# A change to a kernel

A Trainium2 kernel in raw Bass. Each change is traced through the code before it is run; then its result is given, and at the end why.

## The inputs

From the reference program:

~~~python
kernel_name = 'mk_seq_preln_d1_jaxref_r4_826e3a'
_drawn_inputs = setup_inputs
def setup_inputs(seed: int=0):
    np.random.seed(seed)
    _w = jnp.asarray
    def _L0_attn_setup():
        import jax, jax.numpy as jnp
        import numpy as np
        import math
        B, N, E, D = (4, 2048, 256, 64)
        key = jax.random.key(seed)
        kx, kq, kk, kv, ko = jax.random.split(key, 5)
        x = jax.random.normal(kx, (B, N, E), dtype=jnp.float32)
        wq = jnp.sign(jax.random.normal(kq, (D, E), dtype=jnp.float32)) / math.sqrt(E)
        wk = jnp.sign(jax.random.normal(kk, (D, E), dtype=jnp.float32)) / math.sqrt(E)
        wv = jnp.sign(jax.random.normal(kv, (D, E), dtype=jnp.float32)) / math.sqrt(E)
        wo = jnp.sign(jax.random.normal(ko, (E, D), dtype=jnp.float32)) / math.sqrt(D)
        return {'x': x, 'wq': wq, 'wk': wk, 'wv': wv, 'wo': wo}
    _L0_attn_in = _L0_attn_setup()
    def _L0_ffn_setup():
        import jax, jax.numpy as jnp
        import numpy as np
        import math
        BETA = 0.9
        THRESHOLD = 1.0
        NUM_STEPS = 5
        ALPHA = 2.0
        @jax.custom_vjp
        def spike_fn(u):
            return (u > 0).astype(u.dtype)
        def _spike_fwd(u):
            return (spike_fn(u), u)
        def _spike_bwd(u, g):
            s = jnp.pi / 2.0 * ALPHA * u
            return (g * (ALPHA / 2.0) / (1.0 + s * s),)
        spike_fn.defvjp(_spike_fwd, _spike_bwd)
        key = jax.random.key(seed)
        k1, k2, k3 = jax.random.split(key, 3)
        n_embd = 256
        x = jax.random.normal(k1, (4, 512, n_embd), dtype=jnp.float32)
        W_fc = jax.random.normal(k2, (4 * n_embd, n_embd), dtype=jnp.float32) / math.sqrt(n_embd)
        W_proj = jax.random.normal(k3, (n_embd, 4 * n_embd), dtype=jnp.float32) / math.sqrt(4 * n_embd)
        return {'x': x, 'W_fc': W_fc, 'W_proj': W_proj}
    _L0_ffn_in = _L0_ffn_setup()
    _d = {'L0_attn_x': _L0_attn_in['x'], 'L0_attn_wq': _L0_attn_in['wq'], 'L0_attn_wk': _L0_attn_in['wk'], 'L0_attn_wv': _L0_attn_in['wv'], 'L0_attn_wo': _L0_attn_in['wo'], 'L0_ffn_W_fc': _L0_ffn_in['W_fc'], 'L0_ffn_W_proj': _L0_ffn_in['W_proj']}
    _x0 = _d['L0_attn_x']
    _d['L0_attn_x'] = jax.random.normal(jax.random.fold_in(jax.random.key(seed), 1), (8, 1024, 256), dtype=_x0.dtype)
    del _x0
    return _d
def setup_inputs(seed=0):
    import zlib
    import numpy as np
    out = dict(_drawn_inputs(seed))
    spreads = {}
    factors = {}
    for name, (base, spread) in spreads.items():
        noise = np.random.default_rng([zlib.crc32(name.encode()), seed]).standard_normal(out[name].shape)
        drawn = base * np.exp(spread * noise) if base else spread * noise
        out[name] = jnp.asarray(drawn.astype(out[name].dtype))
    for name, factor in factors.items():
        out[name] = (out[name] * factor).astype(out[name].dtype)
    return out
~~~

## The kernel

This version passes the check below. Parts that the changes do not touch are left out, as marked.

~~~python
import concourse.bass as bass
from concourse import mybir
from contextlib import ExitStack
import math
import numpy as np
BATCHES, SEQ, EMB, HEAD, HID = 8, 1024, 256, 64, 1024
P = 128
GROUP = 512
TILES = GROUP // P
GROUPS = BATCHES * SEQ // GROUP
PER_BATCH = SEQ // GROUP
EC = EMB // P
FC = HID // P
GE = TILES * EMB
RING = 4
EPS = 1e-5
ATT_SCALE = math.sqrt(3.0 / HEAD)
BETA, THRESHOLD, NUM_STEPS = 0.9, 1.0, 5
UNROLL = 4
FIRST = 1
LOOPS = (GROUPS - 3 - FIRST) // UNROLL
LAST = FIRST + UNROLL * LOOPS
def spike_counts(y):
    y, one = np.float32(y), np.float32(1.0)
    mem, count = np.float32(0.0), 0
    for _ in range(NUM_STEPS):
        reset = one if mem > np.float32(THRESHOLD) else np.float32(0.0)
        mem = np.float32(np.float32(np.float32(BETA) * mem) + y) - reset * np.float32(THRESHOLD)
        count += int(mem > np.float32(THRESHOLD))
    return count
def spike_thresholds():
    found = []
    for n in range(1, NUM_STEPS + 1):
        low, high = (int(np.float32(v).view(np.int32)) for v in (0.01, 4.0))
        while high - low > 1:
            mid = (low + high) // 2
            if spike_counts(np.int32(mid).view(np.float32)) >= n:
                high = mid
            else:
                low = mid
        found.append(float(np.int32(low).view(np.float32)))
    return found
def build(nc, x, w_kv, w_qq, w_o, w_up, w_down, out):
    f32, f32r = mybir.dt.float32, mybir.dt.float32r
    ACT, ALU = mybir.ActivationFunctionType, mybir.AluOpType
    THETA = spike_thresholds()
# ... lines 47 to 49 left out
    with ExitStack() as ctx:
        def sb(name, shape, dt=f32):
            return ctx.enter_context(nc.sbuf_tensor(name, shape, dt))
        def bank(name):
            return ctx.enter_context(nc.psum_tensor(name, [P, 512], f32))
        def sem(name):
            return ctx.enter_context(nc.semaphore(name))
        wkv_raw = sb("wkv_raw", [P, EC * 2 * HEAD])
        wqq_raw = sb("wqq_raw", [P, EC * 2 * HEAD])
        wo2 = sb("wo2", [P, EMB])
        wkv_h, wkv_l = (sb(f"wkv_{s}", [P, EC, 2 * HEAD], f32r) for s in "hl")
        wqq_h, wqq_l = (sb(f"wqq_{s}", [P, EC, 2 * HEAD], f32r) for s in "hl")
        wup_h, wup_l = (sb(f"wup_{s}", [P, EC, HID], f32r) for s in "hl")
        wdn_h, wdn_l = (sb(f"wdn_{s}", [P, FC, EMB], f32r) for s in "hl")
        ident = sb("ident", [P, P])
        averager = sb("averager", [P, P])
        xs = sb("xs", [P, RING, GE])
        x1 = sb("x1", [P, RING, GE])
        x2n = sb("x2n", [P, GE])
        xT_h, xT_l = (sb(f"xT_{s}", [P, 2, EC, GROUP], f32r) for s in "hl")
        x2T_h, x2T_l = (sb(f"x2T_{s}", [P, 2, EC, GROUP], f32r) for s in "hl")
        qT = sb("qT", [P, 2, GROUP], f32r)
        kvT = sb("kvT", [P, GROUP])
        kv_scaled = sb("kv_scaled", [P, GROUP])
# ... lines 74 to 77 left out
        eo_h, eo_l = (sb(f"eo_{s}", [P, EMB], f32r) for s in "hl")
        relu = sb("relu", [P, 2, GROUP])
        hid = sb("hid", [P, 4, GROUP])
        hid_h, hid_l = (sb(f"hid_{s}", [P, 2, FC, GROUP], f32r) for s in "hl")
        wup_raw = hid[:, :, :].rearrange("p s n -> p (s n)")
        wdn_raw = x1[:, 2:4, :].rearrange("p s n -> p (s n)")
# ... lines 84 to 96 left out
        def by_matmul(r, n):
            return isinstance(r, int) and n < 3
        def turn_banks(n):
            return (work_ps, hid_ps, y_ps)[n]
        def x_turned(r, n, k):
            if by_matmul(r, n):
                return turn_banks(n)[k][:, :]
            return x2n[:, k * GROUP:(k + 1) * GROUP]
        def turn2_banks(r, n):
            return {0: y_ps}.get(n, work_ps) if isinstance(r, int) else work_ps
        def q_bank(r, n):
            return {0: work_ps[1], 2: y_ps[1]}.get(n, work_ps[0]) if isinstance(r, int) else work_ps[0]
        def kv_bank(r, n):
            return {1: y_ps[0]}.get(n, kv_ps) if isinstance(r, int) else kv_ps
        last_banks = work_ps + hid_ps
        first_pair_loaded = sem("first_pair_loaded")
        x_block_loaded = sem("x_block_loaded")
        x_turn, first_x_turn = sem("x_turn"), sem("first_x_turn")
        x_loaded = [sem(f"x_loaded{n}") for n in range(RING)]
        x1_free = [sem(f"x1_free{n}") for n in range(RING)]
        w_loaded = {n: sem(f"w_loaded_{n}") for n in ("kv", "qq", "o", "up", "down")}
        ident_zero, ident_ready, half_ready = sem("ident_zero"), sem("ident_ready"), sem("half_ready")
        averager_ready, mean_done = sem("averager_ready"), sem("mean_done")
        wkv_centred, wqq_centred = sem("wkv_centred"), sem("wqq_centred")
        wkv_high, wkv_ready = sem("wkv_high"), sem("wkv_ready")
        wqq_high, wqq_ready = sem("wqq_high"), sem("wqq_ready")
        wup_high, wup_ready = sem("wup_high"), sem("wup_ready")
        wdn_high, wdn_ready = sem("wdn_high"), sem("wdn_ready")
        stats_done = [sem(f"stats{n}_done") for n in (1, 2)]
        moments_ready = [sem(f"moments{n}_ready") for n in (1, 2)]
        aggregated = [sem(f"moments{n}_aggregated") for n in (1, 2)]
        rstd_ready = [sem(f"rstd{n}_ready") for n in (1, 2)]
        x2n_ready, x2n_turned = sem("x2n_ready"), sem("x2n_turned")
        xT_high, xT_ready = sem("xT_high"), sem("xT_ready")
        x2T_high, x2T_ready = sem("x2T_high"), sem("x2T_ready")
        kvT_done, kvT_ready = sem("kvT_done"), sem("kvT_ready")
        kv_turned, kv_in_scale, kv_high, kv_ready = sem("kv_turned"), sem("kv_in_scale"), sem("kv_high"), sem("kv_ready")
        q_done, q_high, q_ready = sem("q_done"), sem("q_high"), sem("q_ready")
        energy_done, energy_out, energy_ready = sem("energy_done"), sem("energy_out"), sem("energy_ready")
        eo_done, eo_high, eo_ready = sem("eo_done"), sem("eo_high"), sem("eo_ready")
        att_done, x1_ready = sem("att_done"), sem("x1_ready")
        up_done, relu_done, hid_done = sem("up_done"), sem("relu_done"), sem("hid_done")
        hid_high, hid_ready = sem("hid_high"), sem("hid_ready")
        y_done, count_step, out_ready = sem("y_done"), sem("count_step"), sem("out_ready")
        last_y_done, last_step = sem("last_y_done"), sem("last_step")
        y_free = sem("y_free")
        def counted(r, first, per_round):
            assert first > 0 or isinstance(r, int), first
            return r * per_round + first
        def upto(r, n, per=1, plus=0):
            return counted(r, per * n + plus, per * UNROLL)
        def upto_batches(r, n):
            return counted(r, n // PER_BATCH, UNROLL // PER_BATCH)
        def upto_slot(r, n):
            return counted(r, 16 * (n // RING + 1), 16 * UNROLL // RING)
        BLOCK_LOADS = 16 * 4 * EC
        BY_MATMUL = 3
        def steps(eng, step):
            for i in range(0, FIRST):
                step(0, i)
            with eng.Fori(0, LOOPS) as r:
                for j in range(UNROLL):
                    step(r, FIRST + j)
            for i in range(LAST, GROUPS + 1):
                step(0, i)
        def there(r, n):
            return not isinstance(r, int) or 0 <= n < GROUPS
        def is_first(r, i):
            return isinstance(r, int) and i == 0
        def is_last(r, n):
            return isinstance(r, int) and n == GROUPS - 1
        def lane(r, n, which):
            return 1 if isinstance(r, int) and n == 1 else which
        def closes_batch(n):
            return n % PER_BATCH == PER_BATCH - 1
        block = ctx.enter_context(nc.Block())
        @block.sync
        def _(sp):
            def load(r, n):
                if there(r, n - RING):
                    sp.wait_ge(x1_ready, upto(r, n - RING + 1))
                sp.dma_start(xs[:, n % RING, :], x_d[r * UNROLL + n, :, :]).then_inc(x_loaded[n % RING], 16)
            def load_blocks(r, n):
                if not isinstance(r, int) or n > BY_MATMUL:
                    sp.wait_ge(x_turn, upto(r, n - BY_MATMUL))
                for i in range(4):
                    for k in range(EC):
                        dst = x_block[32 * i:32 * (i + 1), k * GROUP:(k + 1) * GROUP]
                        sp.dma_start(dst.rearrange("q (t b e) -> q t b e", t=TILES, b=4), x_blocks[r * UNROLL + n, i, k])\
                            .then_inc(x_block_loaded, 16)
            def store(r, n):
                sp.wait_ge(out_ready, upto(r, n + 1, 2))
                sp.dma_start(out_d[r * UNROLL + n, :, :], x1[:, n % RING, :]).then_inc(x1_free[n % RING], 16)
            def store_last(first, end):
                sp.wait_ge(last_step, end * (NUM_STEPS + 1))
                n, cols = GROUPS - 1, slice(first * EMB, end * EMB)
                sp.dma_start(out_d[n, :, cols], x1[:, n % RING, cols]).then_inc(x1_free[n % RING], 16)
            def step(r, i):
                if there(r, i + RING) and not (isinstance(r, int) and i < 0):
                    load_blocks(r, i + RING)
                if there(r, i + RING + 1):
                    load(r, i + RING + 1)
                if there(r, i - 1):
                    store(r, i - 1)
            sp.dma_start(wkv_raw[:, :], w_kv).then_inc(w_loaded["kv"], 16)
            for pair, loaded in enumerate((first_pair_loaded, x_loaded[0])):
                cols = slice(pair * GE // 2, (pair + 1) * GE // 2)
                sp.dma_start(xs[:, 0, cols], x_d[0, :, cols]).then_inc(loaded, 16)
            sp.dma_start(wqq_raw[:, :], w_qq).then_inc(w_loaded["qq"], 16)
            load(0, 1)
            sp.dma_start(wup_raw, w_up).then_inc(w_loaded["up"], 16)
            sp.dma_start(wdn_raw, w_down).then_inc(w_loaded["down"], 16)
            sp.dma_start(wo2[:, :], w_o).then_inc(w_loaded["o"], 16)
            load(0, 2)
            load(0, 3)
            load_blocks(0, 3)
            for i in range(-1, FIRST):
                step(0, i)
            loops = (GROUPS - RING - 1 - FIRST) // UNROLL
            with sp.Fori(0, loops) as r:
                for j in range(UNROLL):
                    step(r, FIRST + j)
            for i in range(FIRST + UNROLL * loops, GROUPS):
                step(0, i)
            store_last(0, 2)
            store_last(2, 3)
            store_last(3, 4)
            for n, s in enumerate(x1_free):
                sp.wait_ge(s, 16 * (GROUPS // RING + 1 + 2 * (n == (GROUPS - 1) % RING)))
        @block.gpsimd
        def _(pool):
            nc.gpsimd.memset(ident[:, :], 0.0).then_inc(ident_zero, 1)
# ... lines 229 to 234 left out
            def inverse_deviation(r, n, which):
                pool.wait_ge(moments_ready[which], upto(r, n + 1))
                b = lane(r, n, which)
                power = rstd2[:, :] if which else rstd1[:, n % RING, :]
                nc.gpsimd.tensor_tensor(power, ve[b][:, :], neg_half[:, :], ALU.pow)\
                    .then_inc(rstd_ready[which], 1)
            def low_half_of_weights(out_high, raw, high, low, ready, h):
                pool.wait_ge(out_high, h + 1)
                chunks = slice(h * high.shape[1] // 2, (h + 1) * high.shape[1] // 2)
                nc.gpsimd.tensor_tensor(low[:, chunks, :], raw.rearrange("p (k n) -> p k n", k=low.shape[1])[:, chunks, :],
                                        high[:, chunks, :].bitcast(f32), ALU.subtract).then_inc(ready, 1)
            def x_low_half(r, n):
                for k in range(EC):
                    pool.wait_ge(xT_high, upto(r, n, EC, k + 1))
                    last = nc.gpsimd.tensor_tensor(xT_l[:, n % 2, k, :], x_turned(r, n, k),
                                                   xT_h[:, n % 2, k, :].bitcast(f32), ALU.subtract)
                last.then_inc(xT_ready, 1)
            def low_half(r, i, c):
                pool.wait_ge(hid_high, upto(r, i, FC, c + 1))
                nc.gpsimd.tensor_tensor(hid_l[:, i % 2, c, :], hid[:, c % 4, :], hid_h[:, i % 2, c, :].bitcast(f32),
                                        ALU.subtract).then_inc(hid_ready, 1)
            def step(r, i):
                for c in range(FC):
                    if c == 1 and there(r, i + 3):
                        inverse_deviation(r, 2 if is_first(r, i) else i + 3, 0)
                    if c == 4 and there(r, i + 1):
                        inverse_deviation(r, i + 1, 1)
                    if c == 2 and there(r, i + 3) and not is_first(r, i):
                        x_low_half(r, i + 3)
                    if there(r, i):
                        low_half(r, i, c)
                if is_first(r, i):
                    inverse_deviation(r, 3, 0)
# ... lines 268 to 276 left out
        def _(act):
            def high_half_of_weights(centred, raw, high, out_high):
                act.wait_ge(centred, 1)
                nc.scalar.activation(high[:, :, :], raw, ACT.Copy).then_inc(out_high, 1)
            def half_of_columns(loaded, raw, high, out_high, h):
                act.wait_ge(loaded, 16)
                chunks = slice(h * high.shape[1] // 2, (h + 1) * high.shape[1] // 2)
                nc.scalar.activation(high[:, chunks, :], raw.rearrange("p (k n) -> p k n", k=high.shape[1])[:, chunks, :],
                                     ACT.Copy).then_inc(out_high, 1)
            def rectify(r, i, c):
                act.wait_ge(up_done, upto(r, i, FC, c + 1))
                if there(r, i - 1) or c > 1:
                    act.wait_ge(hid_done, upto(r, i, FC, c - 1))
                nc.scalar.activation(relu[:, c % 2, :], hid_ps[c % 2][:, :], ACT.Relu).then_inc(relu_done, 1)
            def square(r, i, c):
                act.wait_ge(relu_done, upto(r, i, FC, c + 1))
                if there(r, i - 1) or c > 3:
                    act.wait_ge(hid_ready, upto(r, i, FC, c - 3))
                nc.scalar.activation(hid[:, c % 4, :], relu[:, c % 2, :], ACT.Square).then_inc(hid_done, 1)
            def high_half(r, i, c):
                act.wait_ge(hid_done, upto(r, i, FC, c + 1))
                nc.scalar.activation(hid_h[:, i % 2, c, :], hid[:, c % 4, :], ACT.Copy).then_inc(hid_high, 1)
            def kvT_out(r, n):
                act.wait_ge(kvT_done, upto(r, n + 1))
                if there(r, n - 1):
                    act.wait_ge(kv_turned, upto(r, n))
                nc.scalar.activation(kvT[:, :], kv_bank(r, n)[:, :], ACT.Copy).then_inc(kvT_ready, 1)
            def kv_high_half(r, n):
                act.wait_ge(kv_in_scale, upto(r, n + 1))
                if there(r, n - 1):
                    act.wait_ge(energy_done, upto(r, n))
                src = kv_scaled[:, :].rearrange("p (a d) -> p a d", d=HEAD)
                dst = kv[:, :, :, 0, :].rearrange("p t s d -> p (t s) d")
                nc.scalar.activation(dst, src, ACT.Copy).then_inc(kv_high, 1)
            def q_high_half(r, n):
                act.wait_ge(q_done, upto(r, n + 1))
                if there(r, n - 2):
                    act.wait_ge(att_done, upto(r, n - 1))
                nc.scalar.activation(qT[:, n % 2, :], q_bank(r, n)[:, :], ACT.Copy).then_inc(q_high, 1)
            def energy_first_half(r, n):
                act.wait_ge(energy_done, upto(r, n + 1))
                if there(r, n - PER_BATCH):
                    act.wait_ge(energy_ready, upto_batches(r, n - 1))
                nc.scalar.activation(energy_half[:, :], e_ps[:, 0:HEAD], ACT.Copy, scale=ATT_SCALE)\
                    .then_inc(energy_out, 1)
            def eo_high_half(r, n):
                act.wait_ge(eo_done, upto_batches(r, n + 1))
                if there(r, n - 2):
                    act.wait_ge(att_done, upto(r, n - 1))
                nc.scalar.activation(eo_h[:, :], e_ps[:, 0:EMB], ACT.Copy).then_inc(eo_high, 1)
            def xT_high_half(r, n):
                if by_matmul(r, n):
                    act.wait_ge(first_x_turn, n + 1)
                else:
                    act.wait_ge(x_turn, upto(r, n + 1 - BY_MATMUL))
                if there(r, n - 2):
                    act.wait_ge(q_done, upto(r, n - 1))
                for k in range(EC):
                    nc.scalar.activation(xT_h[:, n % 2, k, :], x_turned(r, n, k), ACT.Copy).then_inc(xT_high, 1)
            def x2T_high_half(r, n):
                act.wait_ge(x2n_turned, upto(r, n + 1))
                if there(r, n - 2):
                    act.wait_ge(up_done, upto(r, n - 1, FC))
                for k in range(EC):
                    nc.scalar.activation(x2T_h[:, n % 2, k, :], turn2_banks(r, n)[k][:, :], ACT.Copy).then_inc(x2T_high, 1)
            def first_step():
                for c in range(FC):
# ... lines 344 to 360 left out
                kv_high_half(0, 3)
            def step(r, i):
                if is_first(r, i):
                    first_step()
                    return
                for c in range(FC):
                    if there(r, i):
                        rectify(r, i, c)
                        if c:
                            high_half(r, i, c - 1)
                        square(r, i, c)
                    if c == 0 and there(r, i + 2):
                        q_high_half(r, i + 2)
                    if there(r, i + 2) and closes_batch(i + 2):
                        if c == 1:
                            energy_first_half(r, i + 2)
                        if c == 2:
                            eo_high_half(r, i + 2)
                    if c == 1 and there(r, i + 3):
                        xT_high_half(r, i + 3)
                    if c == 6 and there(r, i + 3):
                        kvT_out(r, i + 3)
                    if c == 6 and there(r, i + 1):
                        x2T_high_half(r, i + 1)
                if there(r, i):
                    high_half(r, i, FC - 1)
                if there(r, i + 3):
                    kv_high_half(r, i + 3)
            high_half_of_weights(wkv_centred, wkv_raw[:, :], wkv_h, wkv_high)
            high_half_of_weights(wqq_centred, wqq_raw[:, :], wqq_h, wqq_high)
            xT_high_half(0, 0)
            xT_high_half(0, 1)
            kvT_out(0, 0)
            kv_high_half(0, 0)
            half_of_columns(w_loaded["up"], wup_raw, wup_h, wup_high, 0)
            q_high_half(0, 0)
            kvT_out(0, 1)
            kv_high_half(0, 1)
            half_of_columns(w_loaded["up"], wup_raw, wup_h, wup_high, 1)
            energy_first_half(0, PER_BATCH - 1)
            q_high_half(0, 1)
            eo_high_half(0, PER_BATCH - 1)
            half_of_columns(w_loaded["down"], wdn_raw, wdn_h, wdn_high, 0)
            half_of_columns(w_loaded["down"], wdn_raw, wdn_h, wdn_high, 1)
            x2T_high_half(0, 0)
            steps(act, step)
        @block.vector
        def _(dve):
            def as_f32(half):
                return half.bitcast(f32)
            nc.vector.memset(credit[:, 0:1], 0.0).then_inc(y_free, 2)
            for n, s in enumerate(x1_free):
                nc.vector.memset(credit[:, 1 + n:2 + n], 0.0).then_inc(s, 16)
            def low_half_of_weights(out_high, raw, high, low, ready):
                dve.wait_ge(out_high, 1)
                nc.vector.tensor_tensor(low[:, :, :], raw.rearrange("p (k n) -> p k n", k=low.shape[1]),
                                        as_f32(high[:, :, :]), ALU.subtract).then_inc(ready, 1)
            def centre_weights(loaded, raw, first, centred):
                dve.wait_ge(loaded, 16)
                dve.wait_ge(mean_done, first + 1)
                w = raw.rearrange("p (k n) -> p k n", k=EC)
                mean = (y_ps[0], e_ps)[first][:, 0:2 * HEAD].unsqueeze(1).broadcast_to([P, EC, 2 * HEAD])
                nc.vector.tensor_tensor(w, w, mean, ALU.subtract).then_inc(centred, 1)
            def kv_scale(r, n):
                dve.wait_ge(kv_turned, upto(r, n + 1))
                dve.wait_ge(rstd_ready[0], upto(r, n + 1))
                if there(r, n - 1):
                    dve.wait_ge(kv_ready, upto(r, n))
                by_token = rstd1[:, n % RING, :].unsqueeze(2).broadcast_to([P, TILES, 2 * HEAD])
                nc.vector.tensor_tensor(kv_scaled[:, :].rearrange("p (t d) -> p t d", t=TILES),
                                        kv_bank(r, n)[:, :].rearrange("p (t d) -> p t d", t=TILES),
                                        by_token, ALU.mult).then_inc(kv_in_scale, 1)
            def kv_low_half(r, n):
                dve.wait_ge(kv_high, upto(r, n + 1))
                src = kv_scaled[:, :].rearrange("p (a d) -> p a d", d=HEAD)
                high = kv[:, :, :, 0, :].rearrange("p t s d -> p (t s) d")
                low = kv[:, :, :, 1, :].rearrange("p t s d -> p (t s) d")
                nc.vector.tensor_tensor(low, src, as_f32(high), ALU.subtract).then_inc(kv_ready, 1)
            def moments(r, n, which):
                b = lane(r, n, which)
# ... lines 441 to 471 left out
            def residual(r, n):
                dve.wait_ge(att_done, upto(r, n + 1))
                dve.wait_ge(x1_free[n % RING], upto_slot(r, n))
                for t in range(TILES):
                    cols = slice(t * EMB, (t + 1) * EMB)
                    att = work_ps[t // 2][:, (t % 2) * EMB:(t % 2 + 1) * EMB]
                    last = nc.vector.scalar_tensor_tensor(x1[:, n % RING, cols], att, rstd1[:, n % RING, t:t + 1],
                                                          xs[:, n % RING, cols], ALU.mult, ALU.add)
                last.then_inc(x1_ready, 1)
                dve.wait_ge(x1_ready, upto(r, n + 1))
            def xT_low_half(r, n):
                for k in range(EC):
                    dve.wait_ge(xT_high, upto(r, n, EC, k + 1))
                    last = nc.vector.tensor_tensor(xT_l[:, n % 2, k, :], x_turned(r, n, k),
                                                   as_f32(xT_h[:, n % 2, k, :]), ALU.subtract)
                last.then_inc(xT_ready, 1)
            def x2T_low_half(r, n):
                for k in range(EC):
                    dve.wait_ge(x2T_high, upto(r, n, EC, k + 1))
                    last = nc.vector.tensor_tensor(x2T_l[:, n % 2, k, :], turn2_banks(r, n)[k][:, :],
                                                   as_f32(x2T_h[:, n % 2, k, :]), ALU.subtract)
                last.then_inc(x2T_ready, 1)
            def turn_blocks(r, n):
                dve.wait_ge(x_block_loaded, counted(r, BLOCK_LOADS * (n - BY_MATMUL + 1), BLOCK_LOADS * UNROLL))
                dve.wait_ge(x2n_turned, upto(r, n - 2))
                nc.vector.transpose(x2n[:, :], x_block[:, :]).then_inc(x_turn, 1)
            def q_low_half(r, n):
                dve.wait_ge(q_high, upto(r, n + 1))
                nc.vector.tensor_tensor(qT[HEAD:P, n % 2, :], q_bank(r, n)[HEAD:P, :],
                                        as_f32(qT[HEAD:P, n % 2, :]), ALU.subtract).then_inc(q_ready, 1)
            def energy_sum(r, n):
                dve.wait_ge(energy_out, upto_batches(r, n + 1))
                if there(r, n - PER_BATCH):
                    dve.wait_ge(eo_done, upto_batches(r, n - 1))
                for twice in range(2):
                    last = nc.vector.scalar_tensor_tensor(energy[:, twice, :], e_ps[:, HEAD:P], ATT_SCALE,
                                                          energy_half[:, :], ALU.mult, ALU.add)
                last.then_inc(energy_ready, 1)
            def eo_low_half(r, n):
                dve.wait_ge(eo_high, upto_batches(r, n + 1))
                nc.vector.tensor_tensor(eo_l[:, :], e_ps[:, 0:EMB], as_f32(eo_h[:, :]), ALU.subtract)\
                    .then_inc(eo_ready, 1)
            PAIR_OPS = 2 * (NUM_STEPS + 1)
            COUNTED = PAIR_OPS - 2
            def spikes(r, n, pair, ops):
                for o in ops:
                    level, a = o // 2, o % 2
                    y = y_ps[pair][:, a * EMB:(a + 1) * EMB]
                    acc = cnt[:, pair, a, :]
                    cols = slice((2 * pair + a) * EMB, (2 * pair + a + 1) * EMB)
                    if o == 0:
                        dve.wait_ge(y_done, upto(r, n, 2, pair + 1))
                        if pair:
                            dve.wait_ge(out_ready, upto(r, n, 2, 1))
                    if 2 <= o < PAIR_OPS - 1:
                        dve.wait_ge(count_step, upto(r, n, 2 * COUNTED, pair * COUNTED + o - 1))
                    if o == PAIR_OPS - 1:
                        dve.wait_ge(y_free, upto(r, n, 2, pair + 3))
                    if level == 0:
                        nc.vector.tensor_scalar(acc, y, THETA[0], None, ALU.is_gt).then_inc(count_step, 1)
                    elif level < NUM_STEPS:
                        nc.vector.scalar_tensor_tensor(acc, y, THETA[level], acc, ALU.is_gt, ALU.add)\
                            .then_inc(y_free if o == PAIR_OPS - 3 else count_step, 1)
                    else:
                        nc.vector.scalar_tensor_tensor(x1[:, n % RING, cols], acc, 1.0 / NUM_STEPS,
                                                       x1[:, n % RING, cols], ALU.mult, ALU.add)\
                            .then_inc(out_ready if o == PAIR_OPS - 1 else count_step, 1)
            def last_spikes(t):
# ... lines 540 to 550 left out
                nc.vector.scalar_tensor_tensor(mine, acc, 1.0 / NUM_STEPS, mine, ALU.mult, ALU.add)\
                    .then_inc(last_step, 1)
            def first_moments(r, n):
                if isinstance(r, int) and n == 0:
                    dve.wait_ge(first_pair_loaded, 16)
                else:
                    dve.wait_ge(x_loaded[n % RING], upto_slot(r, n))
                moments(r, n, 0)
# ... lines 559 to 570 left out
                first_moments(0, 3)
                kv_scale(0, 3)
                kv_low_half(0, 3)
            def step(r, i):
                if is_first(r, i):
                    first_step()
                    return
                if there(r, i + 3):
                    turn_blocks(r, i + 3)
                    first_moments(r, i + 3)
                if there(r, i + 2):
                    q_low_half(r, i + 2)
                if there(r, i + 2) and closes_batch(i + 2):
                    energy_sum(r, i + 2)
                if there(r, i + 2) and closes_batch(i + 2):
                    eo_low_half(r, i + 2)
                if there(r, i + 1):
                    residual(r, i + 1)
                    moments(r, i + 1, 1)
                if is_last(r, i - 1):
                    for t in range(TILES):
                        last_spikes(t)
                    return
                if there(r, i - 1):
                    spikes(r, i - 1, 0, range(0, PAIR_OPS // 2))
                if there(r, i + 1):
                    normalise(r, i + 1)
                if there(r, i - 1):
                    spikes(r, i - 1, 0, range(PAIR_OPS // 2, PAIR_OPS))
                if there(r, i + 1):
                    x2T_low_half(r, i + 1)
                if there(r, i + 3):
                    kv_scale(r, i + 3)
                    kv_low_half(r, i + 3)
                if there(r, i - 1):
                    spikes(r, i - 1, 1, range(PAIR_OPS))
            centre_weights(w_loaded["kv"], wkv_raw[:, :], 0, wkv_centred)
            centre_weights(w_loaded["qq"], wqq_raw[:, :], 1, wqq_centred)
            first_moments(0, 0)
            low_half_of_weights(wkv_high, wkv_raw[:, :], wkv_h, wkv_l, wkv_ready)
            xT_low_half(0, 0)
            low_half_of_weights(wqq_high, wqq_raw[:, :], wqq_h, wqq_l, wqq_ready)
            first_moments(0, 1)
            xT_low_half(0, 1)
            kv_scale(0, 0)
            kv_low_half(0, 0)
            q_low_half(0, 0)
            kv_scale(0, 1)
            kv_low_half(0, 1)
            energy_sum(0, PER_BATCH - 1)
            q_low_half(0, 1)
            eo_low_half(0, PER_BATCH - 1)
            residual(0, 0)
            moments(0, 0, 1)
            normalise(0, 0)
            x2T_low_half(0, 0)
            steps(dve, step)
        @block.tensor
        def _(pe):
            mm = nc.tensor.matmul
            pe.wait_ge(ident_ready, 1)
            def three(dst, a, b, start, stop):
                mm(dst, a[0], b[0], start=start, stop=False)
                mm(dst, a[0], b[1], start=False, stop=False)
                return mm(dst, a[1], b[0], start=False, stop=stop)
            def keep_warm(rounds, idle=y_ps[1]):
                with pe.Fori(0, rounds) as _:
                    for _ in range(UNROLL):
                        nc.tensor.transpose(idle[:, 0:P], ident[:, :], ident[:, :])
            def turn_first(r, n):
                if n == 2:
                    pe.wait_ge(x2T_ready, 1)
                for t in range(TILES):
                    if n:
                        pe.wait_ge(x_loaded[n], 16)
                    elif t % 2 == 0:
                        pe.wait_ge((first_pair_loaded, x_loaded[0])[t // 2], 16)
                    for k in range(EC):
                        at = t * EMB + k * P
                        last = nc.tensor.transpose(turn_banks(n)[k][:, t * P:(t + 1) * P], xs[:, n, at:at + P], ident[:, :])
                last.then_inc(first_x_turn, 1)
            def average_weights(loaded, raw, first):
                pe.wait_ge(loaded, 16)
                for k in range(EC):
                    last = mm((y_ps[0], e_ps)[first][:, 0:2 * HEAD], averager[:, :], raw[:, k * 2 * HEAD:(k + 1) * 2 * HEAD],
                              start=(k == 0), stop=(k == EC - 1))
                last.then_inc(mean_done, 1)
            def turn_second(r, n):
                for t in range(TILES):
                    if t % 2 == 0:
                        pe.wait_ge(x2n_ready, upto(r, n, 2, t // 2 + 1))
                    for k in range(EC):
                        at = t * EMB + k * P
                        last = nc.tensor.transpose(turn2_banks(r, n)[k][:, t * P:(t + 1) * P], x2n[:, at:at + P],
                                                   ident[:, :])
                last.then_inc(x2n_turned, 1)
            def project_kv(r, n):
                pe.wait_ge(xT_ready, upto(r, n + 1))
                if there(r, n - 2):
                    pe.wait_ge(kv_ready, upto(r, n))
                if isinstance(r, int) and n == 0:
                    pe.wait_ge(wkv_ready, 1)
                for k in range(EC):
                    last = three(kv_bank(r, n)[:, :], (wkv_h[:, k, :], wkv_l[:, k, :]),
                                 (xT_h[:, n % 2, k, :], xT_l[:, n % 2, k, :]), k == 0, k == EC - 1)
                last.then_inc(kvT_done, 1)
            def turn_kv(r, n):
                pe.wait_ge(kvT_ready, upto(r, n + 1))
                for t in range(TILES):
                    cols = slice(t * P, (t + 1) * P)
                    last = nc.tensor.transpose(kv_bank(r, n)[:, cols], kvT[:, cols], ident[:, :])
                last.then_inc(kv_turned, 1)
            def project_q(r, n):
                if isinstance(r, int) and n < 3:
                    pe.wait_ge(xT_ready, n + 1)
                    pe.wait_ge(wqq_ready, 1)
                else:
                    pe.wait_ge(x2T_ready, upto(r, n - 1))
                for k in range(EC):
                    last = three(q_bank(r, n)[:, :], (wqq_h[:, k, :], wqq_l[:, k, :]),
                                 (xT_h[:, n % 2, k, :], xT_l[:, n % 2, k, :]), k == 0, k == EC - 1)
                last.then_inc(q_done, 1)
            def energy_sum(r, n):
                pe.wait_ge(kv_ready, upto(r, n + 1))
                if not closes_batch(n):
                    if there(r, n - PER_BATCH):
                        pe.wait_ge(eo_ready, upto_batches(r, n))
                for t in range(TILES):
                    flat = [kv[:, t, s, :, :].rearrange("p h d -> p (h d)") for s in range(2)]
                    last = mm(e_ps[:, 0:P], flat[1], flat[0], start=(t == 0 and not closes_batch(n)),
                              stop=(t == TILES - 1 and closes_batch(n)))
                last.then_inc(energy_done, 1)
            def energy_times_wo(r, n):
                pe.wait_ge(energy_ready, upto_batches(r, n + 1))
                if isinstance(r, int) and n == PER_BATCH - 1:
                    pe.wait_ge(w_loaded["o"], 16)
                mm(e_ps[:, 0:EMB], energy[:, :, :].rearrange("p t d -> p (t d)"), wo2[:, :],
                   start=True, stop=True).then_inc(eo_done, 1)
            def attend(r, n):
                pe.wait_ge(eo_ready, upto_batches(r, n + PER_BATCH))
                pe.wait_ge(q_ready, upto(r, n + 2 if there(r, n + 1) and not (isinstance(r, int) and n == 1) else n + 1))
                for t in range(TILES):
                    dst = work_ps[t // 2][:, (t % 2) * EMB:(t % 2 + 1) * EMB]
                    q = qT[:, n % 2, t * P:(t + 1) * P]
                    mm(dst, q, eo_h[:, :], start=True, stop=False)
                    last = mm(dst, q, eo_l[:, :], start=False, stop=True)
                last.then_inc(att_done, 1)
            def project_up(r, i, c):
                if c == 0:
                    pe.wait_ge(x2T_ready, upto(r, i + 1))
                    if isinstance(r, int) and i == 0:
                        pe.wait_ge(wup_ready, 2)
# ... lines 723 to 744 left out
            def last_project_down(t, halves):
                cols = slice(t * P, (t + 1) * P)
                for half in halves:
                    pe.wait_ge(hid_ready, (GROUPS - 1) * FC + (half + 1) * FC // 2)
                    for f in range(half * FC // 2, (half + 1) * FC // 2):
                        last = three(last_banks[t][:, 0:EMB], (hid_h[:, (GROUPS - 1) % 2, f, cols],
                                                               hid_l[:, (GROUPS - 1) % 2, f, cols]),
                                     (wdn_h[:, f, :], wdn_l[:, f, :]), f == 0, f == FC - 1)
                if 1 in halves:
                    last.then_inc(last_y_done, 1)
# ... lines 755 to 773 left out
            def step(r, i):
                if is_first(r, i):
                    first_step()
                    return
                if is_last(r, i - 1):
                    last_project_down(0, [0])
                    last_project_down(1, [0])
                    last_project_down(0, [1])
                    last_project_down(1, [1])
                    last_project_down(2, [0, 1])
                    last_project_down(3, [0, 1])
                    return
                for c in range(FC):
                    if there(r, i):
                        project_up(r, i, c)
                    if there(r, i - 1):
                        project_down(r, i - 1, c)
                    if c == 0 and there(r, i + 2):
                        project_q(r, i + 2)
                    if c == 1 and there(r, i + 2):
                        energy_sum(r, i + 2)
                    if c == 2 and there(r, i + 2) and closes_batch(i + 2):
                        energy_times_wo(r, i + 2)
                    if c == 3 and there(r, i + 1):
                        attend(r, i + 1)
                    if c == 6 and there(r, i + 3):
                        project_kv(r, i + 3)
                    if c == 6 and there(r, i + 1):
                        turn_second(r, i + 1)
                    if c == 7 and there(r, i + 3):
                        turn_kv(r, i + 3)
            keep_warm(4)
            pe.wait_ge(averager_ready, 1)
            average_weights(w_loaded["kv"], wkv_raw, 0)
            average_weights(w_loaded["qq"], wqq_raw, 1)
            turn_first(0, 0)
            turn_first(0, 1)
            keep_warm(8)
            project_kv(0, 0)
            project_q(0, 0)
            turn_kv(0, 0)
            project_kv(0, 1)
            project_q(0, 1)
            turn_kv(0, 1)
            energy_sum(0, 0)
            energy_sum(0, 1)
            keep_warm(4)
            energy_times_wo(0, PER_BATCH - 1)
            keep_warm(2)
            attend(0, 0)
            keep_warm(16)
            turn_second(0, 0)
            keep_warm(4, work_ps[1])
            steps(pe, step)
def kernel(L0_attn_x, L0_attn_wq, L0_attn_wk, L0_attn_wv, L0_attn_wo, L0_ffn_W_fc, L0_ffn_W_proj):
    import concourse.bacc as bacc
    from concourse.bass_utils import run_bass_kernel_spmd
    def chunks(w):
        rows, n = w.shape
        return np.ascontiguousarray(w.reshape(rows // P, P, n).transpose(1, 0, 2).reshape(P, -1))
# ... lines 834 to 844 left out
    args = [nc.dram_tensor(f"{n}_dram", a.shape, mybir.dt.float32, kind="ExternalInput").ap()
            for n, a in arrays.items()]
    out = nc.dram_tensor("out_dram", (BATCHES * SEQ, EMB), mybir.dt.float32, kind="ExternalOutput").ap()
# ... lines 848 to 851 left out
~~~

## The check

Each version is built for the chip and then run in the instruction-level simulator with its race detector on. The run must end, and the outputs must be finite and agree with the reference within bounds. A version can fail by a data race, a semaphore race, a deadlock, NaN or inf, wrong values, a read of memory that it has not written, or a refusal by the build. The simulator fills memory that was never written with NaN and refuses most reads of bytes that still belong to an earlier tile.

## Change 1, to the kernel above

~~~diff
--- before.py
+++ after.py
@@ -17,9 +17,6 @@
 ATT_SCALE = math.sqrt(3.0 / HEAD)
 BETA, THRESHOLD, NUM_STEPS = 0.9, 1.0, 5
 UNROLL = 4
-FIRST = 1
-LOOPS = (GROUPS - 3 - FIRST) // UNROLL
-LAST = FIRST + UNROLL * LOOPS
 def spike_counts(y):
     y, one = np.float32(y), np.float32(1.0)
     mem, count = np.float32(0.0), 0
@@ -58,7 +55,7 @@
         wqq_raw = sb("wqq_raw", [P, EC * 2 * HEAD])
         wo2 = sb("wo2", [P, EMB])
         wkv_h, wkv_l = (sb(f"wkv_{s}", [P, EC, 2 * HEAD], f32r) for s in "hl")
-        wqq_h, wqq_l = (sb(f"wqq_{s}", [P, EC, 2 * HEAD], f32r) for s in "hl")
+        wq_hl = sb("wq_hl", [P, EC, 2, HEAD], f32r)
         wup_h, wup_l = (sb(f"wup_{s}", [P, EC, HID], f32r) for s in "hl")
         wdn_h, wdn_l = (sb(f"wdn_{s}", [P, FC, EMB], f32r) for s in "hl")
         ident = sb("ident", [P, P])
@@ -117,9 +114,9 @@
         w_loaded = {n: sem(f"w_loaded_{n}") for n in ("kv", "qq", "o", "up", "down")}
         ident_zero, ident_ready, half_ready = sem("ident_zero"), sem("ident_ready"), sem("half_ready")
         averager_ready, mean_done = sem("averager_ready"), sem("mean_done")
-        wkv_centred, wqq_centred = sem("wkv_centred"), sem("wqq_centred")
+        wkv_centred, wq_centred = sem("wkv_centred"), sem("wq_centred")
         wkv_high, wkv_ready = sem("wkv_high"), sem("wkv_ready")
-        wqq_high, wqq_ready = sem("wqq_high"), sem("wqq_ready")
+        wq_high, wq_ready = sem("wq_high"), sem("wq_ready")
         wup_high, wup_ready = sem("wup_high"), sem("wup_ready")
         wdn_high, wdn_ready = sem("wdn_high"), sem("wdn_ready")
         stats_done = [sem(f"stats{n}_done") for n in (1, 2)]
@@ -131,7 +128,7 @@
         x2T_high, x2T_ready = sem("x2T_high"), sem("x2T_ready")
         kvT_done, kvT_ready = sem("kvT_done"), sem("kvT_ready")
         kv_turned, kv_in_scale, kv_high, kv_ready = sem("kv_turned"), sem("kv_in_scale"), sem("kv_high"), sem("kv_ready")
-        q_done, q_high, q_ready = sem("q_done"), sem("q_high"), sem("q_ready")
+        q_done, q_high, q_rest, q_ready = sem("q_done"), sem("q_high"), sem("q_rest"), sem("q_ready")
         energy_done, energy_out, energy_ready = sem("energy_done"), sem("energy_out"), sem("energy_ready")
         eo_done, eo_high, eo_ready = sem("eo_done"), sem("eo_high"), sem("eo_ready")
         att_done, x1_ready = sem("att_done"), sem("x1_ready")
@@ -152,12 +149,7 @@
         BLOCK_LOADS = 16 * 4 * EC
         BY_MATMUL = 3
         def steps(eng, step):
-            for i in range(0, FIRST):
-                step(0, i)
-            with eng.Fori(0, LOOPS) as r:
-                for j in range(UNROLL):
-                    step(r, FIRST + j)
-            for i in range(LAST, GROUPS + 1):
+            for i in range(GROUPS + 1):
                 step(0, i)
         def there(r, n):
             return not isinstance(r, int) or 0 <= n < GROUPS
@@ -210,13 +202,7 @@
             load(0, 2)
             load(0, 3)
             load_blocks(0, 3)
-            for i in range(-1, FIRST):
-                step(0, i)
-            loops = (GROUPS - RING - 1 - FIRST) // UNROLL
-            with sp.Fori(0, loops) as r:
-                for j in range(UNROLL):
-                    step(r, FIRST + j)
-            for i in range(FIRST + UNROLL * loops, GROUPS):
+            for i in range(-1, GROUPS):
                 step(0, i)
             store_last(0, 2)
             store_last(2, 3)
@@ -255,7 +241,7 @@
                                         ALU.subtract).then_inc(hid_ready, 1)
             def step(r, i):
                 for c in range(FC):
-                    if c == 1 and there(r, i + 3):
+                    if c == (1 if is_first(r, i) else 3) and there(r, i + 3):
                         inverse_deviation(r, 2 if is_first(r, i) else i + 3, 0)
                     if c == 4 and there(r, i + 1):
                         inverse_deviation(r, i + 1, 1)
@@ -312,7 +298,7 @@
                 act.wait_ge(q_done, upto(r, n + 1))
                 if there(r, n - 2):
                     act.wait_ge(att_done, upto(r, n - 1))
-                nc.scalar.activation(qT[:, n % 2, :], q_bank(r, n)[:, :], ACT.Copy).then_inc(q_high, 1)
+                nc.scalar.activation(qT[0:HEAD, n % 2, :], q_bank(r, n)[0:HEAD, :], ACT.Copy).then_inc(q_high, 1)
             def energy_first_half(r, n):
                 act.wait_ge(energy_done, upto(r, n + 1))
                 if there(r, n - PER_BATCH):
@@ -387,21 +373,22 @@
                 if there(r, i + 3):
                     kv_high_half(r, i + 3)
             high_half_of_weights(wkv_centred, wkv_raw[:, :], wkv_h, wkv_high)
-            high_half_of_weights(wqq_centred, wqq_raw[:, :], wqq_h, wqq_high)
+            act.wait_ge(wq_centred, 1)
+            nc.scalar.activation(wq_hl[:, :, 0, :], wqq_raw.rearrange("p (k s n) -> p k s n", k=EC, s=2)[:, :, 0, :], ACT.Copy).then_inc(wq_high, 1)
             xT_high_half(0, 0)
             xT_high_half(0, 1)
+            half_of_columns(w_loaded["up"], wup_raw, wup_h, wup_high, 0)
             kvT_out(0, 0)
+            q_high_half(0, 0)
+            half_of_columns(w_loaded["up"], wup_raw, wup_h, wup_high, 1)
+            kvT_out(0, 1)
             kv_high_half(0, 0)
-            half_of_columns(w_loaded["up"], wup_raw, wup_h, wup_high, 0)
-            q_high_half(0, 0)
-            kvT_out(0, 1)
+            q_high_half(0, 1)
             kv_high_half(0, 1)
-            half_of_columns(w_loaded["up"], wup_raw, wup_h, wup_high, 1)
+            half_of_columns(w_loaded["down"], wdn_raw, wdn_h, wdn_high, 0)
             energy_first_half(0, PER_BATCH - 1)
-            q_high_half(0, 1)
+            half_of_columns(w_loaded["down"], wdn_raw, wdn_h, wdn_high, 1)
             eo_high_half(0, PER_BATCH - 1)
-            half_of_columns(w_loaded["down"], wdn_raw, wdn_h, wdn_high, 0)
-            half_of_columns(w_loaded["down"], wdn_raw, wdn_h, wdn_high, 1)
             x2T_high_half(0, 0)
             steps(act, step)
         @block.vector
@@ -426,6 +413,8 @@
                 dve.wait_ge(rstd_ready[0], upto(r, n + 1))
                 if there(r, n - 1):
                     dve.wait_ge(kv_ready, upto(r, n))
+                if not isinstance(r, int) or n >= 2:
+                    dve.wait_ge(q_ready, 3 if isinstance(r, int) and n == 2 else upto(r, n))
                 by_token = rstd1[:, n % RING, :].unsqueeze(2).broadcast_to([P, TILES, 2 * HEAD])
                 nc.vector.tensor_tensor(kv_scaled[:, :].rearrange("p (t d) -> p t d", t=TILES),
                                         kv_bank(r, n)[:, :].rearrange("p (t d) -> p t d", t=TILES),
@@ -497,8 +486,12 @@
                 nc.vector.transpose(x2n[:, :], x_block[:, :]).then_inc(x_turn, 1)
             def q_low_half(r, n):
                 dve.wait_ge(q_high, upto(r, n + 1))
-                nc.vector.tensor_tensor(qT[HEAD:P, n % 2, :], q_bank(r, n)[HEAD:P, :],
-                                        as_f32(qT[HEAD:P, n % 2, :]), ALU.subtract).then_inc(q_ready, 1)
+                dve.wait_ge(kv_ready, 2 if isinstance(r, int) and n < 3 else upto(r, n + 1))
+                nc.vector.tensor_tensor(kv_scaled[HEAD:P, :], q_bank(r, n)[0:HEAD, :],
+                                        as_f32(qT[0:HEAD, n % 2, :]), ALU.subtract).then_inc(q_rest, 1)
+                dve.wait_ge(q_rest, upto(r, n + 1))
+                nc.vector.tensor_tensor(qT[HEAD:P, n % 2, :], q_bank(r, n)[HEAD:P, :], kv_scaled[HEAD:P, :], ALU.add)\
+                    .then_inc(q_ready, 1)
             def energy_sum(r, n):
                 dve.wait_ge(energy_out, upto_batches(r, n + 1))
                 if there(r, n - PER_BATCH):
@@ -577,11 +570,12 @@
                     return
                 if there(r, i + 3):
                     turn_blocks(r, i + 3)
-                    first_moments(r, i + 3)
                 if there(r, i + 2):
                     q_low_half(r, i + 2)
                 if there(r, i + 2) and closes_batch(i + 2):
                     energy_sum(r, i + 2)
+                if there(r, i + 3):
+                    first_moments(r, i + 3)
                 if there(r, i + 2) and closes_batch(i + 2):
                     eo_low_half(r, i + 2)
                 if there(r, i + 1):
@@ -605,18 +599,20 @@
                 if there(r, i - 1):
                     spikes(r, i - 1, 1, range(PAIR_OPS))
             centre_weights(w_loaded["kv"], wkv_raw[:, :], 0, wkv_centred)
-            centre_weights(w_loaded["qq"], wqq_raw[:, :], 1, wqq_centred)
+            centre_weights(w_loaded["qq"], wqq_raw[:, :], 1, wq_centred)
             first_moments(0, 0)
             low_half_of_weights(wkv_high, wkv_raw[:, :], wkv_h, wkv_l, wkv_ready)
             xT_low_half(0, 0)
-            low_half_of_weights(wqq_high, wqq_raw[:, :], wqq_h, wqq_l, wqq_ready)
+            dve.wait_ge(wq_high, 1)
+            nc.vector.tensor_tensor(wq_hl[:, :, 1, :], wqq_raw.rearrange("p (k s n) -> p k s n", k=EC, s=2)[:, :, 0, :], as_f32(wq_hl[:, :, 0, :]),
+                                    ALU.subtract).then_inc(wq_ready, 1)
+            xT_low_half(0, 1)
             first_moments(0, 1)
-            xT_low_half(0, 1)
             kv_scale(0, 0)
             kv_low_half(0, 0)
-            q_low_half(0, 0)
             kv_scale(0, 1)
             kv_low_half(0, 1)
+            q_low_half(0, 0)
             energy_sum(0, PER_BATCH - 1)
             q_low_half(0, 1)
             eo_low_half(0, PER_BATCH - 1)
@@ -683,12 +679,14 @@
             def project_q(r, n):
                 if isinstance(r, int) and n < 3:
                     pe.wait_ge(xT_ready, n + 1)
-                    pe.wait_ge(wqq_ready, 1)
+                    pe.wait_ge(wq_ready, 1)
                 else:
                     pe.wait_ge(x2T_ready, upto(r, n - 1))
+                both = [wq_hl[:, k, :, :].rearrange("p s d -> p (s d)") for k in range(EC)]
+                mm(q_bank(r, n)[:, :], both[0], xT_h[:, n % 2, 0, :], start=True, stop=False)
                 for k in range(EC):
-                    last = three(q_bank(r, n)[:, :], (wqq_h[:, k, :], wqq_l[:, k, :]),
-                                 (xT_h[:, n % 2, k, :], xT_l[:, n % 2, k, :]), k == 0, k == EC - 1)
+                    mm(q_bank(r, n)[0:HEAD, :], wq_hl[:, k, 0, :], xT_l[:, n % 2, k, :], start=False, stop=False)
+                last = mm(q_bank(r, n)[:, :], both[1], xT_h[:, n % 2, 1, :], start=False, stop=True)
                 last.then_inc(q_done, 1)
             def energy_sum(r, n):
                 pe.wait_ge(kv_ready, upto(r, n + 1))
@@ -808,7 +806,7 @@
             average_weights(w_loaded["qq"], wqq_raw, 1)
             turn_first(0, 0)
             turn_first(0, 1)
-            keep_warm(8)
+            keep_warm(3)
             project_kv(0, 0)
             project_q(0, 0)
             turn_kv(0, 0)
@@ -817,11 +815,11 @@
             turn_kv(0, 1)
             energy_sum(0, 0)
             energy_sum(0, 1)
-            keep_warm(4)
+            keep_warm(2)
             energy_times_wo(0, PER_BATCH - 1)
             keep_warm(2)
             attend(0, 0)
-            keep_warm(16)
+            keep_warm(12)
             turn_second(0, 0)
             keep_warm(4, work_ps[1])
             steps(pe, step)
~~~

### Trace

1. Hunks, in order.
 - `FIRST`, `LOOPS`, `LAST` removed; `steps` and the sync loop become plain ranges.
 - `wqq_h`/`wqq_l` become `wq_hl` `[P, EC, 2, HEAD]`; semaphores renamed, `q_rest` new.
 - Pool: `inverse_deviation(.., i+3, 0)` moves from c=1 to c=3, except in the first step.
 - ACT: `q_high_half` writes `qT[0:HEAD]` only; new write of `wq_hl[:, :, 0, :]`; prologue reordered.
 - DVE: `kv_scale` gains a `q_ready` wait; `q_low_half` becomes two operations through `kv_scaled[HEAD:P]`; `first_moments` moves after `energy_sum`; prologue reordered.
 - PE: `project_q` becomes four matmuls; `keep_warm` counts shrink.

2. Unrolling. `GROUPS` = 8*1024/512 = 16. Steps run i = 0..16, formerly 0, then 1..12 in three trips of four, then 13..16. With r = 0, `counted(0, first, ..)` gives `first`, the same number as r*4+j gave. Middle trip i = 6: `there(0, 9)`, `there(0, 5)` are true; `by_matmul(0, 9)` is false; `q_bank(0, 8)` is `work_ps[0]`. Low edge i = 1: `lane(0, 4, 0)` is 0, and n = 2 is the only lookup, moments(2,1), giving 1. Sync runs i = -1..15 as before; i = 15 does `store(0, 14)`. Counts agree.

3. Weights. `wqq_raw.rearrange("p (k s n) -> p k s n", k=EC, s=2)[:, :, 0, :]` is `[P, 2, 64]`; 2*2*64 = 256 matches the raw width. ACT writes s=0 after `wq_centred`, DVE writes s=1 = raw minus high after `wq_high`. PE waits `wq_ready` 1. Both halves are written as f32r before the first read. `rearrange` is called on the tensor handle rather than on `[:, :]`; the language's own example calls `tensor.rearrange`, so no refusal follows from it. Space shrinks by 1 KiB per partition.

4. `project_q` arithmetic. `both[k]` has columns 0..63 high and 64..127 low. First matmul, `start=True`, writes all 128 rows: top Wh·xh, bottom Wl·xh for k=0. Two matmuls into `[0:HEAD]` with `xT_l` add Wh·xl for k=0 and 1. The last adds k=1 to all rows. Does a partial-row matmul harm rows 64..127? The Trainium skill (PSUM) says that a matmul without `first_mm` adds where the written bit is set, and on trn2 bits go by quadrant and column; rows 0..63 are two whole quadrants, already set. Rows 64..127 are untouched. The top plus the bottom is q to the same three products as `three`. The raw columns must hold wq twice: the old kernel subtracted row 64+d's high part from its own value and used it as the low half of q, which needs that duplication.

5. `q_low_half` values. First: `kv_scaled[HEAD:P]` = `q_bank[0:HEAD]` - high(top). Second: `qT[HEAD:P]` = `q_bank[HEAD:P]` + that. Then the two halves of qT sum to top + bottom. `energy` holds two copies along its columns, so `eo` is repeated on partitions 64..127 and `attend` sums both halves. Values hold.

6. Operands. The first DVE operation reads PSUM at partition 0 and SBUF at partition 0, and writes at partition 64. One PSUM input, one SBUF input: the two-SBUF-input hang condition does not apply. The second reads PSUM 64.. and SBUF 64... All start on quadrant boundaries. The first waits `q_high`, so ACT and DVE do not read the bank together. Nothing illegal appears.

7. Does `kv_scaled` lose live data? The readers of its kv values are ACT `kv_high_half` and DVE `kv_low_half`. In step 6, `q_low_half(8)` waits `kv_ready` 9, given by `kv_low_half(8)` in step 5, which itself waited `kv_high` 9. Prologue: `q_low_half(0)` waits `kv_ready` 2, after `kv_low_half(1)`. In the other direction `kv_scale(9)` waits `q_ready` 9, i.e. `q_low_half(0..8)`, all issued. Last: `kv_scale(15)` in step 12 waits 15, from `q_low_half(14)` of the same step. n = 3 waits 3. These close.

8. n = 2. `kv_scale(0,2)` waits `q_ready` 3, so `q_low_half(0,2)` must come earlier on DVE, or the queue stops. `first_step` is partly left out, so that order is not visible. `q_low_half(0,2)` asks only `kv_ready` 2, which is consistent with it coming before `kv_scale(0,2)`; both constants describe one order. Left unproved, but nothing printed contradicts it.

9. Is there a write after read between `q_low_half(0)` and `q_low_half(1)`? The add of 0 reads `kv_scaled[HEAD:P]`, the subtract of 1 writes it. Waits between: `energy_out` 1, `q_high` 2, `kv_ready` 2; none depends on `q_ready` 1. The order is DVE's own. The Trainium skill calls this queue strict FIFO and warns of stale same-engine read after write; here the older instruction is the reader, with two `energy_sum` operations between, and the writer starts later in the same stream. The first's write was waited by `q_rest` 1. Data is safe. The kernel does guard similar pairs elsewhere (`kv_scale` on `kv_ready`), so a stricter detector is a residual risk. `q_low_half(1)` to `q_low_half(2)` is covered: `residual(0,0)` waits `att_done`, and `attend(0,0)` waits `q_ready` 2.

10. qT. ACT writes qT slot n%2 after `att_done` n-1, i.e. `attend(n-2)` complete; DVE's write follows `q_high`. `attend` waits `q_ready`, whose increment is on the second operation and also implies ACT's write. Safe.

11. Prologue cycle check. PE: `project_kv(0)`, `project_q(0)`, `turn_kv(0)` needs `kvT_out(0)`, which stands before `q_high_half(0)`. `kvT_out(1)` needs `kvT_done` 2, `kv_turned` 1, neither needing `kv_high_half(0)`. `kv_high_half(0)` then meets `kv_scale(0)`. `q_high_half(1)` needs `q_done` 2. `kv_high_half(1)` needs `energy_done` 1, from PE `energy_sum(0,0)` with `kv_ready` 1. DVE `q_low_half(0)` follows. `energy_first_half` needs `energy_done` 2, `eo_high_half` needs `eo_done` from `energy_ready`. The moved `half_of_columns` calls wait only for loads. No cycle. Part of Pool's prologue is left out, but the moved ACT work comes earlier, apart from down 1, still before `eo_high_half`.

12. PSUM in the prologue. `attend(0,0)` overwrites `work_ps` after `q_ready` 2, so both q banks have been read although `q_low_half(0)` is later now. `turn_second(0,0)` takes `y_ps` after `x2n_ready`, later than `kv_scale(1)` on DVE. `keep_warm` only shortens idle transposes into `y_ps[1]`; no order rests on its count.

13. Steady cycle check, step 6. DVE: `turn_blocks(9)`, `q_low_half(8)` (PE c=0, ACT c=0), then for step 5, where group 7 closes its batch, `energy_sum` needs ACT c=1 and PE c=1. ACT square at c=1 waits `hid_ready` 8i-2, from the previous Pool step. Only at c=3 does Pool wait for `first_moments(i+3)`, after which no ACT work of c≤3 hangs on it: square(3) waits 8i. Pool c=2 `x_low_half` needs ACT c=1, which needs `turn_blocks`, first on DVE. `eo_low_half` needs ACT c=2. `kv_scale(i+3)` finds `rstd_ready[0]` later. Had Pool stayed at c=1, it would only wait longer. No cycle. Order among `moments` calls is unchanged, so hidden lane reuse sees the same sequence.

14. Weighing. No printed line leads to a failure. The riskiest new access is the scratch use of `kv_scaled[HEAD:P]`, closed by `dve.wait_ge(kv_ready, ..)` and `dve.wait_ge(q_ready, ..)`, with the pair of step 9 resting on VectorE order and the n = 2 order hidden. A pass is forecast.

Verdict before the run: it passes the check (chance of passing: 77 in 100).

### Result

The version failed with a data race.

~~~text
RaceCondition: Single-core race (core 0)
WRITE(kv_scaled) without proper synchronization with prior op READ(kv_scaled) which is DVE instruction #39, but this WRITE is only synchronized with DVE instructions through #38.
Prior Instruction I-2037 : DVE TensorTensor wait:S[q_rest]>=1 out=[dt.float32r@qT_set+65536:[[1024, 64], [1, 512]]] in=[dt.float32@work_ps1_set+32768:[[512, 64], [1, 512]], dt.float32@kv_scaled_set+32768:[[512, 64], [1, 512]]] op=AluOpType.add  update:S[q_ready]++1
Current Instruction I-2043 : DVE TensorTensor wait:S[kv_ready]>=2 out=[dt.float32@kv_scaled_set+32768:[[512, 64], [1, 512]]] in=[dt.float32@work_ps0_set:[[512, 64], [1, 512]], dt.float32@qT_set+512:[[1024, 64], [1, 512]]] op=AluOpType.subtract  update:S[q_rest]++1
~~~

## Trying a fix

Step 9 names this pair: I-2037, instruction #39, is the add of `q_low_half(0, 0)`, and I-2043 is the subtract of `q_low_half(0, 1)`. Synchronization reaches #38, whose `q_rest` was awaited. The writer must wait for `q_ready` 1; DVE queue order does not satisfy the check.

~~~diff
--- before.py
+++ after.py
@@ -488,4 +488,6 @@
                 dve.wait_ge(q_high, upto(r, n + 1))
                 dve.wait_ge(kv_ready, 2 if isinstance(r, int) and n < 3 else upto(r, n + 1))
+                if there(r, n - 1):
+                    dve.wait_ge(q_ready, upto(r, n))
                 nc.vector.tensor_tensor(kv_scaled[HEAD:P, :], q_bank(r, n)[0:HEAD, :],
                                         as_f32(qT[0:HEAD, n % 2, :]), ALU.subtract).then_inc(q_rest, 1)
~~~

For n = 1 the subtract now waits for `q_ready` 1, given by the older add, so the scratch rows are free. The count is n, and all n increments come from earlier calls in the same queue, so no cycle arises. Later printed rounds already had this order through `kv_scale` or `residual`. No space is added. What remains is a fault hidden behind this one, most likely around the left-out `first_step` and its order for n = 2. Chance of passing: 83 in 100.

The patched version passed the check.

The pass confirms the cure: at n = 1 the added wait orders the overwrite behind the older add; the patched version was not run on a chip. At n = 2 and in the printed later calls it repeats an order that `residual`, `kv_scale` or `kv_ready` already gave. Nothing of the change is given up. The calls for n = 0 and n = 1 are printed ahead of `first_step`. That the call for n = 2 stands in the queue before the one for n = 3 rests on the left-out lines of `first_step`, a guess that the pass bears out.

## Why change 1 failed

The deciding rule comes from the message: for the race detector, queue position on DVE does not order a write after an earlier read; a wait or an explicit drain must, the wait either on that reader's completion or on something that itself follows it, as `att_done` does for n = 2. Before the change `q_low_half` was one operation into `qT` and never touched `kv_scaled`, whose reuse `kv_scale` guarded by waiting for `kv_ready`.

On a chip, only the checker objects, by the Trainium skill's VectorE model. The add's SBUF output starts in quadrant 2. The next DVE operation, the first `energy_sum` write to `energy[:, twice, :]`, starts in quadrant 0, so it is held until all earlier Vector instructions finish. That model has no vendor document behind it, and this case was not run on a chip.

The trace in hindsight. Step 9 found the exact pair, listed the three waits and correctly said that none depends on `q_ready` 1. It then closed with "The order is DVE's own" and "Data is safe", and left the detector as a "residual risk". The check includes a race detector, and the assumption that it accepts DVE queue order was not tested.

The printed code spoke against it. `kv_scale` guards the same buffer against an earlier DVE reader with `dve.wait_ge(kv_ready, upto(r, n))`, and the change itself adds a `q_ready` wait there for the new scratch use.

Step 9 rightly found n = 1 to n = 2 covered. Step 14 then named the pair as resting on VectorE order and still forecast a pass. Its sentence "No printed line leads to a failure" is false: the printed order of calls in the DVE prologue and the printed waits hold this race.

Step 2 also calls n = 2 "the only lookup" at i = 1, though it has just named `lane(0, 4, 0)`. Both are made there, and neither meets the special case `n == 1`, so this had no effect on the result. Step 11 excepts down 1 from the ACT work that comes earlier, but the diff moves that call earlier too, from after `eo_high_half` to before it; this also had no effect.

To carry over. When a change makes a repeated DVE helper use a shared scratch buffer, check that each call's first write follows a wait that covers the previous call's last reader, directly or through another engine's semaphore. For this race detector, order on the DVE queue alone, with no wait or explicit drain between, does not count, even where the engine would keep it.
